# A change to a kernel

A Trainium2 kernel in raw Bass. Each change is traced through the code before it is run; then its result is given, and at the end why.

## The inputs

From the reference program:

~~~python
kernel_name = 'mk_xattn_ffn_d1_seqx_r8_f685d3'
~~~

The reference program's inputs, by name, type and shape:

~~~text
x: float32 [4, 256, 256]
ctx_512: float32 [4, 256, 64]
L0_xattn_Wq: float32 [64, 64]
L0_xattn_Wk: float32 [64, 64]
L0_xattn_gamma_raw: float32 []
L0_ffn_gate_w: float32 [8, 256]
L0_ffn_w1: float32 [8, 128, 256]
L0_ffn_w2: float32 [8, 256, 128]
L0_ffn_w3: float32 [8, 128, 256]
L0_ffn_ws1: float32 [128, 256]
L0_ffn_ws2: float32 [256, 128]
L0_ffn_ws3: float32 [128, 256]
~~~

## The kernel

This version passes the check below. Parts that the changes do not touch are left out, as marked.

~~~python
import concourse.bass as bass
from concourse import mybir
from contextlib import ExitStack
F32 = mybir.dt.float32
F32R = mybir.dt.float32r
ALU = mybir.AluOpType
ACT = mybir.ActivationFunctionType
P = 128
B = 4
N = 256
D = 256
DC = 64
HEADS = 4
T = N // P
KD = D // P
E = 8
INTER = 128
TOPK = int(N * 0.3)
SIM_SCALE = 1.0 / (float(DC // HEADS) ** 0.5 * HEADS)
LOWEST = -3.0e38
ROUNDS = (TOPK + 7) // 8
KTH = (TOPK - 1) % 8
WINDOW = 24
AIM = TOPK - WINDOW // 2 - 1
FIRST_PIVOT = 0.6
DENSITY = 118.0
FILL = 6
SLOTS = 1 + E // 2
def experts_of(slot):
    return [0] if slot == 0 else [2 * slot - 1, 2 * slot]
def attention_ffn(nc, x, ctxT, wqkT, gamma, gateT, w1t, w3t, w2t, ws1t, ws3t, ws2t, out):
    es = ExitStack()
    with es:
        def sb(name, shape, dt=F32):
            return es.enter_context(nc.sbuf_tensor(name, shape, dt))
        def pb(name):
            return es.enter_context(nc.psum_tensor(name, [P, 512], F32))
        def sem(name):
            return es.enter_context(nc.semaphore(name))
        x_sb = sb("x_sb", [P, B, T, D])
# ... lines 41 to 54 left out
        minus_half = sb("minus_half", [P, T])
        plus_half = sb("plus_half", [P, T])
        ones = sb("ones", [P, 1])
        above = sb("above", [P, T, WINDOW])
        euler = sb("euler", [P, T, E])
# ... lines 60 to 73 left out
        over = sb("over", [P, T, N])
        near = sb("near", [P, T, WINDOW])
        place = sb("place", [P, T, WINDOW])
        hit = sb("hit", [P, 1])
        hits = sb("hits", [1, 1], mybir.dt.int32)
        kth_pick = sb("kth_pick", [P, T, WINDOW])
        kth = sb("kth", [P, T])
        sig = [sb(f"sig{i}", [P, T, N]) for i in range(2)]
        masked = sb("masked", [P, T, N])
        st1 = sb("st1", [P, T, 6])
        mv1 = sb("mv1", [P, T, 2])
        var1 = sb("var1", [P, T])
        rs1 = sb("rs1", [P, T])
        c1 = sb("c1", [P, T])
        sc1 = sb("sc1", [P, T])
        mc1 = sb("mc1", [P, T])
        bi1 = sb("bi1", [P, T])
        ln1 = sb("ln1", [P, T, N])
        base = sb("base", [P, T, N])
        x1 = [sb(f"x1_{i}", [P, T, D]) for i in range(2)]
        st2 = sb("st2", [P, T, 6])
        mv2 = sb("mv2", [P, T, 2])
        var2 = sb("var2", [P, T])
        rs2 = sb("rs2", [P, T])
        z = sb("z", [P, T, D])
        z_hi = [sb(f"z_hi{i}", [P, KD, N], F32R) for i in range(2)]
        z_lo = [sb(f"z_lo{i}", [P, KD, N], F32R) for i in range(2)]
        lgx = sb("lgx", [P, T, E + FILL])
        lgT = sb("lgT", [2 * E, N])
        lgp = sb("lgp", [P, T, 2, E])
        lg8 = sb("lg8", [P, T, 8])
        take = sb("take", [P, T, 8])
        rest = sb("rest", [P, T, E + FILL])
        lgd = sb("lgd", [P, T, E])
# ... lines 108 to 120 left out
        fin = [sb(f"fin{b}", [P, T, D]) for b in range(B)]
        ps_a = pb("ps_a")
        ps_b = pb("ps_b")
        ps_h = [pb("ps_h0"), pb("ps_h1")]
        ps_u = [pb("ps_u0"), pb("ps_u1")]
        ps_c = pb("ps_c")
# ... lines 127 to 129 left out
        x_in = [sem(f"x_in{b}") for b in range(B)]
# ... lines 131 to 135 left out
        dve_self = sem("dve_self")
# ... lines 137 to 152 left out
        sim_ready = sem("sim_ready")
        sim_copied = sem("sim_copied")
        tanh_ready = sem("tanh_ready")
        sig_ready = sem("sig_ready")
        stats0_ready = sem("stats0_ready")
        step_ready = sem("step_ready")
        pivot_ready = sem("pivot_ready")
        hit_ready = sem("hit_ready")
        hits_ready = sem("hits_ready")
        fallback = [sem(f"fallback{b}") for b in range(B)]
        lgT_ready = sem("lgT_ready")
        lgT_copied = sem("lgT_copied")
        stats1_ready = sem("stats1_ready")
        norm1_done = sem("norm1_done")
        base_ready = sem("base_ready")
        masked_ready = sem("masked_ready")
        maskT_ready = sem("maskT_ready")
        x1_ready = sem("x1_ready")
        stats2_ready = sem("stats2_ready")
        rs2_ready = sem("rs2_ready")
        z_ready = sem("z_ready")
        zT_ready = sem("zT_ready")
        zhi_ready = sem("zhi_ready")
        zlo_ready = sem("zlo_ready")
        logits_ready = sem("logits_ready")
        lgd_ready = sem("lgd_ready")
        exp_ready = sem("exp_ready")
        comb_ready = sem("comb_ready")
        combT_ready = sem("combT_ready")
# ... lines 182 to 186 left out
        spread_ready = sem("spread_ready")
        gc_ready = sem("gc_ready")
        ghi_ready = sem("ghi_ready")
        glo_ready = sem("glo_ready")
        glo_last = sem("glo_last")
        down_done = sem("down_done")
        fin_ready = sem("fin_ready")
        out_done = sem("out_done")
        block = es.enter_context(nc.Block())
        @block.sync
        def _(sp):
            sp.dma_start(wqk_sb[:, :, :], wqkT).then_inc(ctx0_in, 16)
            sp.dma_start(ctx_sb[:, 0:N], ctxT[:, 0:N]).then_inc(ctx0_in, 16)
            sp.dma_start(x_sb[:, 0, :, :], x[0].rearrange("(t p) d -> p t d", p=P)).then_inc(x_in[0], 16)
            sp.dma_start(up_raw[:, 0, 0, :, :], ws1t).then_inc(w_in[0], 16)
            sp.dma_start(up_raw[:, 0, 1, :, :], ws3t).then_inc(w_in[0], 16)
            sp.dma_start(dn_raw[:, 0, :], ws2t).then_inc(w_in[0], 16)
            for s in range(1, SLOTS):
                e = 2 * s - 2
                sp.dma_start(up_raw[:, 1 + e:3 + e, 0, :, :], w1t[:, e:e + 2, :, :]).then_inc(w_in[s], 16)
                sp.dma_start(up_raw[:, 1 + e:3 + e, 1, :, :], w3t[:, e:e + 2, :, :]).then_inc(w_in[s], 16)
                sp.dma_start(dn_raw[:, 1 + e:3 + e, :], w2t[:, e:e + 2, :]).then_inc(w_in[s], 16)
                if s == 1:
                    sp.dma_start(ctx_sb[:, N:], ctxT[:, N:]).then_inc(ctx_in, 16)
            for b in range(1, B):
                sp.dma_start(x_sb[:, b, :, :], x[b].rearrange("(t p) d -> p t d", p=P)).then_inc(x_in[b], 16)
            for b in range(B):
                sp.wait_ge(fin_ready, b + 1)
                sp.dma_start(out[b].rearrange("(t p) d -> p t d", p=P), fin[b][:, :, :]).then_inc(out_done, 16)
            sp.wait_ge(out_done, 16 * B)
        @block.gpsimd
        def _(pool):
            done = [0]
            def link(ins):
                done[0] += 1
                ins.then_inc(pool_self, 1)
                pool.wait_ge(pool_self, done[0])
            def lower_up(s):
                a, z_ = 2 * s - 1, 2 * s + 1
                pool.wait_ge(w_hi, 2 * s + 1)
                nc.gpsimd.tensor_tensor(up_lo[:, a:z_], up_raw[:, a:z_], up_hi[:, a:z_].bitcast(F32),
                                        ALU.subtract).then_inc(up_lo_ready, 1)
            def lower_down(s):
                a, z_ = 2 * s - 1, 2 * s + 1
                pool.wait_ge(w_hi, 2 * s + 2)
                nc.gpsimd.tensor_tensor(dn_lo[:, a:z_], dn_raw[:, a:z_], dn_hi[:, a:z_].bitcast(F32),
                                        ALU.subtract).then_inc(dn_lo_ready, 1)
            def norm1(b):
                pool.wait_ge(stats1_ready, b + 1)
                link(nc.gpsimd.tensor_scalar(var1[:, :], mv1[:, :, 1], 1e-5, None, ALU.add))
                link(nc.gpsimd.tensor_tensor(rs1[:, :], var1[:, :], minus_half[:, :], ALU.pow))
                if b == 0:
                    pool.wait_ge(gamma_ready, 1)
                link(nc.gpsimd.tensor_scalar(c1[:, :], rs1[:, :], g_rest[:, 0:1], None, ALU.mult))
                nc.gpsimd.tensor_scalar(sc1[:, :], c1[:, :], 1.0, None, ALU.add)
                link(nc.gpsimd.tensor_tensor(mc1[:, :], mv1[:, :, 0], c1[:, :], ALU.mult))
                link(nc.gpsimd.tensor_scalar(bi1[:, :], mc1[:, :], -1.0, None, ALU.mult))
                for t in range(T):
                    last = nc.gpsimd.tensor_scalar(ln1[:, t, :], x_sb[:, b, t, :], sc1[:, t:t + 1],
                                                   bi1[:, t:t + 1], ALU.mult, ALU.add)
                last.then_inc(norm1_done, 1)
            def deviation(b):
                pool.wait_ge(stats0_ready, b + 1)
                link(nc.gpsimd.tensor_tensor(dev[:, :], mv0[:, :, 1], plus_half[:, :], ALU.pow))
                nc.gpsimd.tensor_scalar(step[:, :], dev[:, :], 1.0 / DENSITY, None, ALU.mult).then_inc(step_ready, 1)
            def sigmoid(b):
                pool.wait_ge(tanh_ready, b + 1)
                nc.gpsimd.tensor_scalar(sig[b % 2][:, :, :], sig[b % 2][:, :, :], g_quarter[:, 0:1], g_quarter[:, 0:1],
                                        ALU.mult, ALU.add).then_inc(sig_ready, 1)
            def add_masked(b):
                pool.wait_ge(norm1_done, b + 1)
                pool.wait_ge(masked_ready, T * (b + 1))
                nc.gpsimd.tensor_tensor(base[:, :, :], ln1[:, :, :], masked[:, :, :],
                                        ALU.add).then_inc(base_ready, 1)
            def norm2(b):
                pool.wait_ge(stats2_ready, b + 1)
                link(nc.gpsimd.tensor_scalar(var2[:, :], mv2[:, :, 1], 1e-5, None, ALU.add))
                nc.gpsimd.tensor_tensor(rs2[:, :], var2[:, :], minus_half[:, :], ALU.pow).then_inc(rs2_ready, 1)
            def exps(b):
                pool.wait_ge(lgd_ready, b + 1)
                nc.gpsimd.tensor_tensor(ex[:, :, :], euler[:, :, :], lgd[:, :, :], ALU.pow).then_inc(exp_ready, 1)
            def low_g(b, s):
                i = SLOTS * b + s
                w = N * len(experts_of(s))
                pool.wait_ge(ghi_ready, i + 1)
                nc.gpsimd.tensor_tensor(g_lo[i % 3][:, :w], gc[i % 2][:, :w], g_hi[i % 3][:, :w].bitcast(F32),
                                        ALU.subtract).then_inc(glo_ready, 1)
            nc.gpsimd.memset(plus_half[:, :], 0.5)
            nc.gpsimd.memset(minus_half[:, :], -0.5)
            nc.gpsimd.memset(ident[:, :], 0.0).then_inc(ident_ready, 1)
            pool.wait_ge(ident_ready, 1)
            nc.gpsimd.affine_select(out=ident[:, :], in_=ident[:, :], compare_op=ALU.not_equal, fill=1.0, base=0,
                                    pattern=[[-1, P]], channel_multiplier=1).then_inc(ident_ready, 1)
            nc.gpsimd.memset(ones[:, :], 1.0)
            nc.gpsimd.iota(above[:, :, :], pattern=[[0, T], [-1, WINDOW]], base=TOPK - 1, channel_multiplier=0,
                           allow_small_or_imprecise_dtypes=True).then_inc(above_ready, 1)
            nc.gpsimd.memset(euler[:, :, :], 2.718281828459045)
            nc.gpsimd.memset(lgx[:, :, :], LOWEST)
            nc.gpsimd.memset(take[:, :, :], LOWEST).then_inc(consts_ready, 1)
            link(nc.gpsimd.memset(pick[:, :, :], 0.0))
            for half in range(2):
                last = nc.gpsimd.affine_select(out=pick[:, :, :], in_=pick[:, :, :], compare_op=ALU.not_equal,
                                               fill=1.0, base=-E * half, pattern=[[-1, E], [0, P]],
                                               channel_multiplier=1)
# ... lines 291 to 304 left out
            for b in range(B):
# ... lines 306 to 328 left out
                if b + 2 < B:
                    norm1(b + 2)
        @block.scalar
        def _(act):
            nc.scalar.preload_act_table(ACT.Silu)
            act.dma_start(gamma_sb[:, :], gamma.partition_broadcast(P)).then_inc(gamma_in, 16)
            act.dma_start(gate_sb[:, :, :], gateT).then_inc(gate_in, 16)
            def upper_parts(s):
                ps = experts_of(s)
                a, z_ = ps[0], ps[-1] + 1
                act.wait_ge(w_in[s], 48)
                nc.scalar.activation(up_hi[:, a:z_], up_raw[:, a:z_], ACT.Copy).then_inc(w_hi, 1)
                nc.scalar.activation(dn_hi[:, a:z_], dn_raw[:, a:z_], ACT.Copy).then_inc(w_hi, 1)
            def copy_qk(b):
                act.wait_ge(qk_ready, b + 1)
                for a in range(2):
                    nc.scalar.activation(qkT[:, a, :], ps_b[a * DC:(a + 1) * DC, 0:N], ACT.Copy)\
                        .then_inc(qk_copied, 1)
            def copy_scores(b):
                v = ps_b[:, :].rearrange("p (t n) -> p t n", t=T)
                if b >= 2:
                    act.wait_ge(masked_ready, T * (b - 1))
                for t in range(T):
                    act.wait_ge(sim_ready, b + 1)
                    nc.scalar.activation(scores[b % 2][:, t, :], v[:, t, :], ACT.Copy).then_inc(sim_copied, 1)
                nc.scalar.activation(sig[b % 2][:, :, :], v, ACT.Tanh, scale=SIM_SCALE / 2).then_inc(tanh_ready, 1)
            def high_z(b):
                act.wait_ge(zT_ready, b + 1)
                if b >= 2:
                    act.wait_ge(u_ready, SLOTS * (b - 1))
                nc.scalar.activation(z_hi[b % 2][:, :, :], ps_b[:, :].rearrange("p (k n) -> p k n", k=KD),
                                     ACT.Copy).then_inc(zhi_ready, 1)
            def copy_logits(b):
                act.wait_ge(lgT_ready, b + 1)
                nc.scalar.activation(lgT[:, :], ps_a[0:2 * E, 0:N], ACT.Copy).then_inc(lgT_copied, 1)
            def copy_combT(b):
                act.wait_ge(combT_ready, b + 1)
                if b >= 1:
                    act.wait_ge(spread_ready, 4 * b)
                nc.scalar.activation(combT[:, :], ps_a[0:2 * E, 0:N], ACT.Copy).then_inc(combT_copied, 1)
            def silu(b, s):
                i = SLOTS * b + s
                w = N * len(experts_of(s))
                act.wait_ge(h_ready, i + 1)
                if i >= 2:
                    act.wait_ge(prod_ready, i - 1)
                nc.scalar.activation(sil[i % 2][:, :w], ps_h[i % 2][:, :w], ACT.Silu).then_inc(silu_ready, 1)
            def high_g(b, s):
                i = SLOTS * b + s
                w = N * len(experts_of(s))
                if s == 0:
                    act.wait_ge(prod_ready, i + 1)
                else:
                    act.wait_ge(gc_ready, 4 * b + s)
                if i >= 3:
                    act.wait_ge(down_done, i - 2)
                nc.scalar.activation(g_hi[i % 3][:, :w], gc[i % 2][:, :w], ACT.Copy).then_inc(ghi_ready, 1)
            copy_qk(0)
            copy_scores(0)
            act.wait_ge(gamma_in, 16)
            nc.scalar.activation(g_tanh[:, :], gamma_sb[:, :], ACT.Tanh, scale=0.5).then_inc(gamma_tanh, 1)
            upper_parts(0)
            copy_qk(1)
            upper_parts(1)
            copy_scores(1)
            act.wait_ge(gate_in, 16)
            nc.scalar.activation(gate_r[:, :, 0, :], gate_sb[:, :, :], ACT.Copy).then_inc(gate_hi, 1)
            upper_parts(2)
            act.wait_ge(pick_ready, 1)
            nc.scalar.activation(pick_r[:, :, :], pick[:, :, :], ACT.Copy).then_inc(pick_rounded, 1)
            upper_parts(3)
            upper_parts(4)
            high_z(0)
            for b in range(B):
                silu(b, 0)
                copy_logits(b)
                if b + 2 < B:
                    copy_qk(b + 2)
                high_g(b, 0)
                silu(b, 1)
                if b + 2 < B:
                    copy_scores(b + 2)
                silu(b, 2)
                silu(b, 3)
                copy_combT(b)
                high_g(b, 1)
                silu(b, 4)
                high_g(b, 2)
                high_g(b, 3)
                if b + 1 < B:
                    high_z(b + 1)
                high_g(b, 4)
        @block.vector
        def _(dve):
            done = [0]
            near_mark = [0] * T
            def link(ins):
                done[0] += 1
                ins.then_inc(dve_self, 1)
                dve.wait_ge(dve_self, done[0])
            def stats(src, st, mv, ready):
                for t in range(T):
                    last = nc.vector.bn_stats(st[:, t, :], src[:, t, :])
                link(last)
                for t in range(T):
                    last = nc.vector.bn_aggr(mv[:, t, :], st[:, t, :])
                last.then_inc(ready, 1)
            def norm1(b):
                dve.wait_ge(x_in[b], 16)
                if b >= 1:
                    dve.wait_ge(norm1_done, b)
                stats(x_sb[:, b], st1, mv1, stats1_ready)
            def above_pivot(b, n):
                for t in range(T):
                    last = nc.vector.tensor_scalar(over[:, t, :], scores[b % 2][:, t, :], pivot[n][:, t:t + 1], 0.0,
                                                   ALU.is_gt, ALU.add, accum_out=count[:, t:t + 1])
                return last
            def score_stats(b):
                for t in range(T):
                    dve.wait_ge(sim_copied, T * b + t + 1)
                    last = nc.vector.bn_stats(st0[:, t, :], scores[b % 2][:, t, :])
                link(last)
                for t in range(T):
                    last = nc.vector.bn_aggr(mv0[:, t, :], st0[:, t, :])
                last.then_inc(stats0_ready, 1)
            def first_pivot(b):
                dve.wait_ge(stats0_ready, b + 1)
                dve.wait_ge(step_ready, b + 1)
                link(nc.vector.scalar_tensor_tensor(pivot[0][:, :], dev[:, :], FIRST_PIVOT, mv0[:, :, 0],
                                                    ALU.mult, ALU.add))
                link(above_pivot(b, 0))
            def second_pivot(b):
                link(nc.vector.scalar_tensor_tensor(delta[:, :], count[:, :], float(AIM), step[:, :],
                                                    ALU.subtract, ALU.mult))
                link(nc.vector.tensor_tensor(pivot[1][:, :], pivot[0][:, :], delta[:, :], ALU.add))
                link(above_pivot(b, 1))
            def drop_above(b):
                link(nc.vector.scalar_tensor_tensor(left[:, :, :], over[:, :, :], LOWEST, scores[b % 2][:, :, :],
                                                    ALU.mult, ALU.add))
            def take_near(b, r):
                for t in range(T):
                    if r > 0:
                        dve.wait_ge(dve_self, near_mark[t])
                        nc.vector.match_replace(out=left[:, t, :], in_to_replace=near[:, t, 8 * r - 8:8 * r],
                                                in_values=left[:, t, :], imm_value=LOWEST).then_inc(dve_self, 1)
                        done[0] += 1
                        near_mark[t] = done[0]
                for t in range(T):
                    if r > 0:
                        dve.wait_ge(dve_self, near_mark[t])
                    nc.vector.max(near[:, t, 8 * r:8 * r + 8], left[:, t, :]).then_inc(dve_self, 1)
                    done[0] += 1
                    near_mark[t] = done[0]
            def pick_kth(b):
                dve.wait_ge(dve_self, near_mark[T - 1])
                dve.wait_ge(above_ready, 1)
                link(nc.vector.tensor_tensor(place[:, :, :], above[:, :, :],
                                             count[:, :].unsqueeze(2).broadcast_to([P, T, WINDOW]), ALU.is_equal))
                if b >= 1:
                    dve.wait_ge(hits_ready, b)
                nc.vector.tensor_reduce(hit[:, :], place[:, :, :], axis=mybir.AxisListType.XY, op=ALU.add)\
                    .then_inc(hit_ready, 1)
                last = nc.vector.tensor_tensor(kth_pick[:, :, :], near[:, :, :], place[:, :, :], ALU.mult)
                link(last)
                link(nc.vector.tensor_reduce(kth[:, :], kth_pick[:, :, :], axis=mybir.AxisListType.X, op=ALU.add))
            def check_hits(b):
                dve.wait_ge(hits_ready, b + 1)
                link(nc.vector.tensor_copy(hits[:, :], ps_a[0:1, 0:1]))
                all_hits = dve.value_load(hits[0:1, 0:1], min_val=0, max_val=N)
                with dve.If(all_hits < N):
                    n = 0
                    for r in range(ROUNDS):
                        src = scores[b % 2] if r == 0 else left
                        for t in range(T):
                            if r > 0:
                                dve.wait_ge(fallback[b], n - 1)
                            nc.vector.max(top8[:, t, :], src[:, t, :]).then_inc(fallback[b], 1)
                            n += 1
                        if r == ROUNDS - 1:
                            break
                        for t in range(T):
                            dve.wait_ge(fallback[b], n - 1)
                            nc.vector.match_replace(out=left[:, t, :], in_to_replace=top8[:, t, :],
                                                    in_values=src[:, t, :], imm_value=LOWEST)\
                                .then_inc(fallback[b], 1)
                            n += 1
                    dve.wait_ge(fallback[b], n)
                    nc.vector.tensor_copy(kth[:, :], top8[:, :, KTH]).then_inc(fallback[b], 1)
                    dve.wait_ge(fallback[b], n + 1)
            def mask(b):
                dve.wait_ge(sig_ready, b + 1)
                for t in range(T):
                    nc.vector.scalar_tensor_tensor(masked[:, t, :], scores[b % 2][:, t, :], kth[:, t:t + 1],
                                                   sig[b % 2][:, t, :], ALU.is_ge, ALU.mult).then_inc(masked_ready, 1)
            def lower_up0():
                dve.wait_ge(w_hi, 1)
                nc.vector.tensor_tensor(up_lo[:, 0], up_raw[:, 0], up_hi[:, 0].bitcast(F32),
                                        ALU.subtract).then_inc(up_lo0_ready, 1)
            def lower_down0():
                dve.wait_ge(w_hi, 2)
                nc.vector.tensor_tensor(dn_lo[:, 0], dn_raw[:, 0], dn_hi[:, 0].bitcast(F32),
                                        ALU.subtract).then_inc(dn_lo0_ready, 1)
            def residual1(b):
                dve.wait_ge(maskT_ready, b + 1)
                dve.wait_ge(base_ready, b + 1)
                if b >= 2:
                    dve.wait_ge(fin_ready, b - 1)
                nc.vector.tensor_tensor(x1[b % 2][:, :, :], base[:, :, :],
                                        ps_a[:, :].rearrange("p (t n) -> p t n", t=T), ALU.add).then_inc(x1_ready, 1)
                dve.wait_ge(x1_ready, b + 1)
                stats(x1[b % 2], st2, mv2, stats2_ready)
            def norm2(b):
                dve.wait_ge(rs2_ready, b + 1)
                dve.wait_ge(stats2_ready, b + 1)
                for t in range(T):
                    nc.vector.tensor_scalar(z[:, t, :], x1[b % 2][:, t, :], mv2[:, t, 0:1], rs2[:, t:t + 1],
                                            ALU.subtract, ALU.mult).then_inc(z_ready, 1)
            def low_z(b):
                dve.wait_ge(zhi_ready, b + 1)
                nc.vector.tensor_tensor(z_lo[b % 2][:, :, :], ps_b[:, :].rearrange("p (k n) -> p k n", k=KD),
                                        z_hi[b % 2][:, :, :].bitcast(F32), ALU.subtract).then_inc(zlo_ready, 1)
            def route_a(b):
                dve.wait_ge(logits_ready, b + 1)
                link(nc.vector.tensor_copy(lgp[:, :, :, :],
                                           ps_a[:, 0:T * 2 * E].rearrange("p (t a e) -> p t a e", t=T, a=2)))
                link(nc.vector.tensor_tensor(lgx[:, :, 0:E], lgp[:, :, 0, :], lgp[:, :, 1, :], ALU.add))
                for t in range(T):
                    last = nc.vector.max(lg8[:, t, :], lgx[:, t, 0:E])
                link(last)
                nc.vector.tensor_copy(take[:, :, 0:2], lg8[:, :, 0:2]).then_inc(dve_self, 1)
                done[0] += 1
                if b >= 1:
                    dve.wait_ge(exp_ready, b)
                nc.vector.tensor_tensor(lgd[:, :, :], lgx[:, :, 0:E], lg8[:, :, 0:1].broadcast_to([P, T, E]),
                                        ALU.subtract).then_inc(lgd_ready, 1)
                dve.wait_ge(dve_self, done[0])
                for t in range(T):
                    last = nc.vector.match_replace(out=rest[:, t, :], in_to_replace=take[:, t, :],
                                                   in_values=lgx[:, t, :], imm_value=LOWEST)
                link(last)
                link(nc.vector.tensor_tensor(chosen[:, :, :], lgx[:, :, 0:E], rest[:, :, 0:E], ALU.not_equal))
            def route_b(b):
                dve.wait_ge(exp_ready, b + 1)
                nc.vector.tensor_reduce(exs[:, :], ex[:, :, :], axis=mybir.AxisListType.X, op=ALU.add)\
                    .then_inc(dve_self, 1)
                done[0] += 1
                nc.vector.tensor_tensor(exc[:, :, :], ex[:, :, :], chosen[:, :, :], ALU.mult)
                dve.wait_ge(dve_self, done[0])
                link(nc.vector.reciprocal(exr[:, :], exs[:, :]))
                link(nc.vector.tensor_tensor(comb[:, :, :], exc[:, :, :],
                                             exr[:, :].unsqueeze(2).broadcast_to([P, T, E]), ALU.mult))
                link(nc.vector.tensor_copy(comb_r[:, :, 0, :], comb[:, :, :]))
                nc.vector.tensor_tensor(comb_r[:, :, 1, :], comb[:, :, :], comb_r[:, :, 0, :].bitcast(F32),
                                        ALU.subtract).then_inc(comb_ready, 1)
            def gate_values(b, s):
                i = SLOTS * b + s
                w = N * len(experts_of(s))
                dve.wait_ge(silu_ready, i + 1)
                dve.wait_ge(u_ready, i + 1)
                if s == 0:
                    if i >= 2:
                        dve.wait_ge(glo_ready, i - 1)
                    nc.vector.tensor_tensor(gc[i % 2][:, :w], sil[i % 2][:, :w], ps_u[i % 2][:, :w],
                                            ALU.mult).then_inc(prod_ready, 1)
                else:
                    if 4 * b + s > 2:
                        dve.wait_ge(gc_ready, 4 * b + max(s - 2, 0))
                    nc.vector.tensor_tensor(prod[i % 2][:, :w], sil[i % 2][:, :w], ps_u[i % 2][:, :w],
                                            ALU.mult).then_inc(prod_ready, 1)
            def weigh_values(b, s):
                i = SLOTS * b + s
                if i >= 2:
                    dve.wait_ge(glo_ready, i - 1)
                dve.wait_ge(prod_ready, i + 1)
                dve.wait_ge(spread_ready, 4 * b + s)
                nc.vector.tensor_tensor(gc[i % 2][:, :], prod[i % 2][:, :], ps_c[:, :], ALU.mult).then_inc(gc_ready, 1)
            def low_g(b, s):
                i = SLOTS * b + s
                dve.wait_ge(gc_ready, 4 * b + s)
                dve.wait_ge(ghi_ready, i + 1)
                nc.vector.tensor_tensor(g_lo[i % 3][:, :], gc[i % 2][:, :], g_hi[i % 3][:, :].bitcast(F32),
                                        ALU.subtract).then_inc(glo_last, 1)
            def residual2(b):
                dve.wait_ge(down_done, SLOTS * (b + 1))
                nc.vector.tensor_tensor(fin[b][:, :, :], x1[b % 2][:, :, :],
                                        ps_y[:, :].rearrange("p (t d) -> p t d", t=T), ALU.add).then_inc(fin_ready, 1)
            norm1(0)
            score_stats(0)
            dve.wait_ge(gamma_tanh, 1)
            nc.vector.tensor_scalar(g_rest[:, :], g_tanh[:, :], -0.5, 0.5, ALU.mult, ALU.add)
            nc.vector.tensor_scalar(g_quarter[:, :], g_tanh[:, :], 0.125, 0.125, ALU.mult, ALU.add)\
                .then_inc(gamma_ready, 1)
            lower_up0()
            first_pivot(0)
            second_pivot(0)
            drop_above(0)
            for r in range(WINDOW // 8):
                take_near(0, r)
            pick_kth(0)
            check_hits(0)
            mask(0)
            score_stats(1)
            dve.wait_ge(gate_hi, 1)
            nc.vector.tensor_tensor(gate_r[:, :, 1, :], gate_sb[:, :, :], gate_r[:, :, 0, :].bitcast(F32),
                                    ALU.subtract).then_inc(gate_ready, 1)
            residual1(0)
            first_pivot(1)
            norm2(0)
            second_pivot(1)
            low_z(0)
            drop_above(1)
            for b in range(B):
                if b + 1 < B:
                    take_near(b + 1, 0)
                gate_values(b, 0)
                if b + 1 < B:
                    take_near(b + 1, 1)
                if b == 0:
                    dve.wait_ge(consts_ready, 1)
                route_a(b)
                if b == 0:
                    lower_down0()
                    norm1(1)
                if b + 1 < B:
                    take_near(b + 1, 2)
                    pick_kth(b + 1)
                gate_values(b, 1)
                if b >= 1:
                    residual2(b - 1)
                if b + 1 < B:
                    check_hits(b + 1)
                route_b(b)
                if b + 1 < B:
                    mask(b + 1)
                gate_values(b, 2)
                weigh_values(b, 1)
                if b + 1 < B:
                    residual1(b + 1)
                gate_values(b, 3)
                weigh_values(b, 2)
                if b + 1 < B:
                    norm2(b + 1)
                weigh_values(b, 3)
                gate_values(b, 4)
                if b + 2 < B:
                    score_stats(b + 2)
                if b + 1 < B:
                    low_z(b + 1)
                weigh_values(b, 4)
                if b + 2 < B:
                    norm1(b + 2)
                    first_pivot(b + 2)
                    second_pivot(b + 2)
                    drop_above(b + 2)
            low_g(B - 1, SLOTS - 1)
            residual2(B - 1)
        @block.tensor
        def _(pe):
            def keep_warm(n):
                pe.wait_ge(ident_ready, 2)
                for _ in range(n):
                    nc.tensor.matmul(ps_y[:, 0:P], ident[:, :], ident[:, :], start=True, stop=True)
            def project(b):
                if b == 0:
                    pe.wait_ge(ctx0_in, 32)
                else:
                    pe.wait_ge(ctx_in, 16)
                    pe.wait_ge(tanh_ready, b)
                    if b >= 2:
                        pe.wait_ge(zlo_ready, b - 1)
                nc.tensor.matmul(ps_b[:, 0:N], wqk_sb[:, :, :].rearrange("p a c -> p (a c)"),
                                 ctx_sb[:, b * N:(b + 1) * N], start=True, stop=True).then_inc(qk_ready, 1)
            def similar(b):
                pe.wait_ge(qk_copied, 2 * b + 2)
                for t in range(T):
                    last = nc.tensor.matmul(ps_b[:, t * N:(t + 1) * N], qkT[:, 0, t * P:(t + 1) * P], qkT[:, 1, :],
                                            start=True, stop=True)
                last.then_inc(sim_ready, 1)
            def sum_hits(b):
                if b >= 1:
                    pe.wait_ge(lgd_ready, b)
                pe.wait_ge(ident_ready, 2)
                pe.wait_ge(above_ready, 1)
                pe.wait_ge(hit_ready, b + 1)
                nc.tensor.matmul(ps_a[0:1, 0:1], ones[:, :], hit[:, :], start=True, stop=True).then_inc(hits_ready, 1)
            def transpose_masked(b):
                for t in range(T):
                    pe.wait_ge(masked_ready, T * b + t + 1)
                    for j in range(T):
                        last = nc.tensor.transpose(ps_a[:, j * N + t * P:j * N + (t + 1) * P],
                                                   masked[:, t, j * P:(j + 1) * P], ident[:, :])
                last.then_inc(maskT_ready, 1)
            def transpose_z(b):
                pe.wait_ge(tanh_ready, min(b + 2, B))
                for t in range(T):
                    pe.wait_ge(z_ready, T * b + t + 1)
                    for k in range(KD):
                        last = nc.tensor.transpose(ps_b[:, k * N + t * P:k * N + (t + 1) * P],
                                                   z[:, t, k * P:(k + 1) * P], ident[:, :])
                last.then_inc(zT_ready, 1)
            def logits(b):
# ... lines 730 to 732 left out
                pe.wait_ge(zlo_ready, b + 1)
                pe.wait_ge(x1_ready, b + 1)
                n = 0
                for zz in (z_hi, z_lo):
                    for k in range(KD):
                        last = nc.tensor.matmul(ps_a[0:2 * E, 0:N], gate_r[:, k, :, :].rearrange("p a e -> p (a e)"),
                                                zz[b % 2][:, k, :], start=(n == 0), stop=(n == 2 * KD - 1))
                        n += 1
                last.then_inc(lgT_ready, 1)
            def transpose_logits(b):
                pe.wait_ge(lgT_copied, b + 1)
                for t in range(T):
                    last = nc.tensor.transpose(ps_a[:, t * 2 * E:(t + 1) * 2 * E], lgT[:, t * P:(t + 1) * P],
                                               ident[0:2 * E, 0:2 * E])
                last.then_inc(logits_ready, 1)
            def transpose_comb(b):
                pe.wait_ge(comb_ready, b + 1)
                for t in range(T):
                    last = nc.tensor.transpose(ps_a[0:2 * E, t * P:(t + 1) * P],
                                               comb_r[:, t, :, :].rearrange("p a e -> p (a e)").bitcast(F32),
                                               ident[:, :])
                last.then_inc(combT_ready, 1)
            def up(b, s):
                i = SLOTS * b + s
                if s == 0:
                    pe.wait_ge(zhi_ready, b + 1)
                if b == 0:
                    pe.wait_ge(w_hi, 2 * s + 2)
                    if s == 0:
                        pe.wait_ge(up_lo0_ready, 1)
                    else:
                        pe.wait_ge(up_lo_ready, s)
                if i >= 2:
                    pe.wait_ge(silu_ready, i - 1)
                    pe.wait_ge(prod_ready, i - 1)
                for a, (bank, ready) in enumerate(((ps_h, h_ready), (ps_u, u_ready))):
                    for n, e in enumerate(experts_of(s)):
                        dst = bank[i % 2][:, n * N:(n + 1) * N]
                        m = 0
                        for w, zz in ((up_hi, z_hi), (up_lo, z_hi), (up_hi, z_lo)):
                            if zz is z_lo:
                                pe.wait_ge(zlo_ready, b + 1)
                            for k in range(KD):
                                last = nc.tensor.matmul(dst, w[:, e, a, k, :], zz[b % 2][:, k, :],
                                                        start=(m == 0), stop=(m == 3 * KD - 1))
                                m += 1
                    last.then_inc(ready, 1)
            def spread(b, s):
                if s == 1:
                    pe.wait_ge(combT_copied, b + 1)
                if b == 0 and s == 1:
                    pe.wait_ge(pick_rounded, 1)
                if b > 0 or s > 1:
                    pe.wait_ge(gc_ready, 4 * b + s - 1)
                for n in range(2):
                    last = nc.tensor.matmul(ps_c[:, n * N:(n + 1) * N], pick_r[:, 2 * s - 2 + n, :], combT[:, :],
                                            start=True, stop=True)
                last.then_inc(spread_ready, 1)
            def down(b, s):
                i = SLOTS * b + s
                if s == 0 and b >= 1:
                    pe.wait_ge(fin_ready, b)
                if b == 0 and s == 0:
                    pe.wait_ge(dn_lo0_ready, 1)
                elif b == 0:
                    pe.wait_ge(dn_lo_ready, s)
                pe.wait_ge(ghi_ready, i + 1)
                if i == SLOTS * B - 1:
                    pe.wait_ge(glo_last, 1)
                else:
                    pe.wait_ge(glo_ready, i + 1)
                for n, e in enumerate(experts_of(s)):
                    for t in range(T):
                        tok = slice(n * N + t * P, n * N + (t + 1) * P)
                        for m, (g, w) in enumerate(((g_hi, dn_hi), (g_hi, dn_lo), (g_lo, dn_hi))):
                            last = nc.tensor.matmul(ps_y[:, t * D:(t + 1) * D], g[i % 3][:, tok], w[:, e, :],
                                                    start=(s == 0 and t == 0 and m == 0),
                                                    stop=(s == SLOTS - 1 and n == 1 and m == 2),
                                                    skip_group_check=True)
                last.then_inc(down_done, 1)
# ... lines 813 to 823 left out
            for b in range(B):
                up(b, 0)
                logits(b)
                if b >= 1:
                    down(b - 1, 3)
                if b + 2 < B:
                    project(b + 2)
                transpose_logits(b)
                up(b, 1)
                if b + 2 < B:
                    similar(b + 2)
                if b >= 1:
                    down(b - 1, 4)
                up(b, 2)
                if b + 1 < B:
                    sum_hits(b + 1)
                up(b, 3)
                transpose_comb(b)
                down(b, 0)
                spread(b, 1)
                if b + 1 < B:
                    transpose_masked(b + 1)
                up(b, 4)
                spread(b, 2)
                down(b, 1)
                spread(b, 3)
# ... lines 850 to 855 left out
def kernel(**inputs):
# ... lines 857 to 860 left out
    def up_layout(w):
        e = w.shape[0]
        return w.transpose(2, 0, 1).reshape(KD, P, e, INTER).transpose(1, 2, 0, 3)
# ... lines 864 to 878 left out
    args = [nc.dram_tensor(k, v.shape, mybir.dt.from_np(v.dtype), kind="ExternalInput").ap()
            for k, v in arrays.items()]
    args.append(nc.dram_tensor("out_x", (B, N, D), F32, kind="ExternalOutput").ap())
# ... lines 882 to 885 left out
~~~

## The check

Each version is built for the chip and then run in the instruction-level simulator with its race detector on. The run must end, and the outputs must be finite and agree with the reference within bounds. A version can fail by a data race, a semaphore race, a deadlock, NaN or inf, wrong values, a read of memory that it has not written, or a refusal by the build. The simulator fills memory that was never written with NaN and refuses most reads of bytes that still belong to an earlier tile.

## Change 1, to the kernel above

~~~diff
--- before.py
+++ after.py
@@ -80,8 +80,8 @@
         kth = sb("kth", [P, T])
         sig = [sb(f"sig{i}", [P, T, N]) for i in range(2)]
         masked = sb("masked", [P, T, N])
-        st1 = sb("st1", [P, T, 6])
-        mv1 = sb("mv1", [P, T, 2])
+        st1 = [sb(f"st1_{i}", [P, T, 6]) for i in range(2)]
+        mv1 = [sb(f"mv1_{i}", [P, T, 2]) for i in range(2)]
         var1 = sb("var1", [P, T])
         rs1 = sb("rs1", [P, T])
         c1 = sb("c1", [P, T])
@@ -95,6 +95,8 @@
         mv2 = sb("mv2", [P, T, 2])
         var2 = sb("var2", [P, T])
         rs2 = sb("rs2", [P, T])
+        mr2 = sb("mr2", [P, T])
+        bi2 = sb("bi2", [P, T])
         z = sb("z", [P, T, D])
         z_hi = [sb(f"z_hi{i}", [P, KD, N], F32R) for i in range(2)]
         z_lo = [sb(f"z_lo{i}", [P, KD, N], F32R) for i in range(2)]
@@ -198,6 +200,7 @@
             sp.dma_start(wqk_sb[:, :, :], wqkT).then_inc(ctx0_in, 16)
             sp.dma_start(ctx_sb[:, 0:N], ctxT[:, 0:N]).then_inc(ctx0_in, 16)
             sp.dma_start(x_sb[:, 0, :, :], x[0].rearrange("(t p) d -> p t d", p=P)).then_inc(x_in[0], 16)
+            sp.dma_start(x_sb[:, 1, :, :], x[1].rearrange("(t p) d -> p t d", p=P)).then_inc(x_in[1], 16)
             sp.dma_start(up_raw[:, 0, 0, :, :], ws1t).then_inc(w_in[0], 16)
             sp.dma_start(up_raw[:, 0, 1, :, :], ws3t).then_inc(w_in[0], 16)
             sp.dma_start(dn_raw[:, 0, :], ws2t).then_inc(w_in[0], 16)
@@ -208,7 +211,7 @@
                 sp.dma_start(dn_raw[:, 1 + e:3 + e, :], w2t[:, e:e + 2, :]).then_inc(w_in[s], 16)
                 if s == 1:
                     sp.dma_start(ctx_sb[:, N:], ctxT[:, N:]).then_inc(ctx_in, 16)
-            for b in range(1, B):
+            for b in range(2, B):
                 sp.dma_start(x_sb[:, b, :, :], x[b].rearrange("(t p) d -> p t d", p=P)).then_inc(x_in[b], 16)
             for b in range(B):
                 sp.wait_ge(fin_ready, b + 1)
@@ -233,13 +236,13 @@
                                         ALU.subtract).then_inc(dn_lo_ready, 1)
             def norm1(b):
                 pool.wait_ge(stats1_ready, b + 1)
-                link(nc.gpsimd.tensor_scalar(var1[:, :], mv1[:, :, 1], 1e-5, None, ALU.add))
+                link(nc.gpsimd.tensor_scalar(var1[:, :], mv1[b % 2][:, :, 1], 1e-5, None, ALU.add))
                 link(nc.gpsimd.tensor_tensor(rs1[:, :], var1[:, :], minus_half[:, :], ALU.pow))
                 if b == 0:
                     pool.wait_ge(gamma_ready, 1)
                 link(nc.gpsimd.tensor_scalar(c1[:, :], rs1[:, :], g_rest[:, 0:1], None, ALU.mult))
                 nc.gpsimd.tensor_scalar(sc1[:, :], c1[:, :], 1.0, None, ALU.add)
-                link(nc.gpsimd.tensor_tensor(mc1[:, :], mv1[:, :, 0], c1[:, :], ALU.mult))
+                link(nc.gpsimd.tensor_tensor(mc1[:, :], mv1[b % 2][:, :, 0], c1[:, :], ALU.mult))
                 link(nc.gpsimd.tensor_scalar(bi1[:, :], mc1[:, :], -1.0, None, ALU.mult))
                 for t in range(T):
                     last = nc.gpsimd.tensor_scalar(ln1[:, t, :], x_sb[:, b, t, :], sc1[:, t:t + 1],
@@ -261,7 +264,9 @@
             def norm2(b):
                 pool.wait_ge(stats2_ready, b + 1)
                 link(nc.gpsimd.tensor_scalar(var2[:, :], mv2[:, :, 1], 1e-5, None, ALU.add))
-                nc.gpsimd.tensor_tensor(rs2[:, :], var2[:, :], minus_half[:, :], ALU.pow).then_inc(rs2_ready, 1)
+                link(nc.gpsimd.tensor_tensor(rs2[:, :], var2[:, :], minus_half[:, :], ALU.pow))
+                link(nc.gpsimd.tensor_tensor(mr2[:, :], mv2[:, :, 0], rs2[:, :], ALU.mult))
+                nc.gpsimd.tensor_scalar(bi2[:, :], mr2[:, :], -1.0, None, ALU.mult).then_inc(rs2_ready, 1)
             def exps(b):
                 pool.wait_ge(lgd_ready, b + 1)
                 nc.gpsimd.tensor_tensor(ex[:, :, :], euler[:, :, :], lgd[:, :, :], ALU.pow).then_inc(exp_ready, 1)
@@ -352,6 +357,12 @@
                     act.wait_ge(sim_ready, b + 1)
                     nc.scalar.activation(scores[b % 2][:, t, :], v[:, t, :], ACT.Copy).then_inc(sim_copied, 1)
                 nc.scalar.activation(sig[b % 2][:, :, :], v, ACT.Tanh, scale=SIM_SCALE / 2).then_inc(tanh_ready, 1)
+            def norm2(b):
+                act.wait_ge(x1_ready, b + 1)
+                act.wait_ge(rs2_ready, b + 1)
+                for t in range(T):
+                    nc.scalar.activation(z[:, t, :], x1[b % 2][:, t, :], ACT.Identity, bias=bi2[:, t:t + 1],
+                                         scale=rs2[:, t:t + 1]).then_inc(z_ready, 1)
             def high_z(b):
                 act.wait_ge(zT_ready, b + 1)
                 if b >= 2:
@@ -398,6 +409,7 @@
             nc.scalar.activation(pick_r[:, :, :], pick[:, :, :], ACT.Copy).then_inc(pick_rounded, 1)
             upper_parts(3)
             upper_parts(4)
+            norm2(0)
             high_z(0)
             for b in range(B):
                 silu(b, 0)
@@ -414,6 +426,8 @@
                 high_g(b, 1)
                 silu(b, 4)
                 high_g(b, 2)
+                if b + 1 < B:
+                    norm2(b + 1)
                 high_g(b, 3)
                 if b + 1 < B:
                     high_z(b + 1)
@@ -435,9 +449,9 @@
                 last.then_inc(ready, 1)
             def norm1(b):
                 dve.wait_ge(x_in[b], 16)
-                if b >= 1:
-                    dve.wait_ge(norm1_done, b)
-                stats(x_sb[:, b], st1, mv1, stats1_ready)
+                if b >= 2:
+                    dve.wait_ge(norm1_done, b - 1)
+                stats(x_sb[:, b], st1[b % 2], mv1[b % 2], stats1_ready)
             def above_pivot(b, n):
                 for t in range(T):
                     last = nc.vector.tensor_scalar(over[:, t, :], scores[b % 2][:, t, :], pivot[n][:, t:t + 1], 0.0,
@@ -537,12 +551,6 @@
                                         ps_a[:, :].rearrange("p (t n) -> p t n", t=T), ALU.add).then_inc(x1_ready, 1)
                 dve.wait_ge(x1_ready, b + 1)
                 stats(x1[b % 2], st2, mv2, stats2_ready)
-            def norm2(b):
-                dve.wait_ge(rs2_ready, b + 1)
-                dve.wait_ge(stats2_ready, b + 1)
-                for t in range(T):
-                    nc.vector.tensor_scalar(z[:, t, :], x1[b % 2][:, t, :], mv2[:, t, 0:1], rs2[:, t:t + 1],
-                                            ALU.subtract, ALU.mult).then_inc(z_ready, 1)
             def low_z(b):
                 dve.wait_ge(zhi_ready, b + 1)
                 nc.vector.tensor_tensor(z_lo[b % 2][:, :, :], ps_b[:, :].rearrange("p (k n) -> p k n", k=KD),
@@ -613,6 +621,7 @@
                 nc.vector.tensor_tensor(fin[b][:, :, :], x1[b % 2][:, :, :],
                                         ps_y[:, :].rearrange("p (t d) -> p t d", t=T), ALU.add).then_inc(fin_ready, 1)
             norm1(0)
+            norm1(1)
             score_stats(0)
             dve.wait_ge(gamma_tanh, 1)
             nc.vector.tensor_scalar(g_rest[:, :], g_tanh[:, :], -0.5, 0.5, ALU.mult, ALU.add)
@@ -633,7 +642,6 @@
                                     ALU.subtract).then_inc(gate_ready, 1)
             residual1(0)
             first_pivot(1)
-            norm2(0)
             second_pivot(1)
             low_z(0)
             drop_above(1)
@@ -648,16 +656,15 @@
                 route_a(b)
                 if b == 0:
                     lower_down0()
-                    norm1(1)
+                gate_values(b, 1)
                 if b + 1 < B:
                     take_near(b + 1, 2)
                     pick_kth(b + 1)
-                gate_values(b, 1)
                 if b >= 1:
                     residual2(b - 1)
+                route_b(b)
                 if b + 1 < B:
                     check_hits(b + 1)
-                route_b(b)
                 if b + 1 < B:
                     mask(b + 1)
                 gate_values(b, 2)
@@ -666,8 +673,6 @@
                     residual1(b + 1)
                 gate_values(b, 3)
                 weigh_values(b, 2)
-                if b + 1 < B:
-                    norm2(b + 1)
                 weigh_values(b, 3)
                 gate_values(b, 4)
                 if b + 2 < B:
@@ -835,9 +840,9 @@
                 if b >= 1:
                     down(b - 1, 4)
                 up(b, 2)
+                up(b, 3)
                 if b + 1 < B:
                     sum_hits(b + 1)
-                up(b, 3)
                 transpose_comb(b)
                 down(b, 0)
                 spread(b, 1)
~~~

### Trace

1. Diff, in order.
- `st1`, `mv1` become lists of two; new `mr2`, `bi2` of shape [P, T].
- SP: the `x_sb[:, 1]` load moves ahead of the slot-0 weights; the later loop starts at 2 (`x_in[1]` still gets 16 once).
- Pool `norm1`: reads `mv1[b % 2]`.
- Pool `norm2`: links `rs2`, adds `mr2`, `bi2`; `rs2_ready` moves to `bi2`.
- ACT: new `norm2(b)` writes `z`, increments `z_ready`; called before `high_z(0)` and between `high_g(b, 2)` and `high_g(b, 3)`.
- DVE: `norm1` waits `norm1_done >= b - 1` from b = 2; `norm2` and its calls removed; `norm1(1)` moved to the start; `gate_values(b, 1)` moved before `take_near(b + 1, 2)`; `route_b(b)` moved before `check_hits(b + 1)`.
- PE: `sum_hits(b + 1)` moved after `up(b, 3)`; it writes `ps_a[0:1, 0:1]`.

2. Two-slot `st1`/`mv1`: can DVE overwrite a slot Pool still reads? b = 0 and 1 use slots 0 and 1 with no earlier user. b = 2 waits `norm1_done >= 1`; that increment is on the last `ln1` of Pool `norm1(0)`, behind links covering both reads of `mv1[0]`. b = 3 waits for 2, which covers slot 1. Inside `stats`, `link(last)` stands between bn_stats and bn_aggr; the increment rides on the last bn_aggr. `norm1(1)` at the start waits only `x_in[1] >= 16`, and its single DMA precedes everything on SP that needs compute. Closed by `dve.wait_ge(norm1_done, b - 1)`.

3. Pool `norm2`: `rs2` is linked before `mr2`, `mr2` is linked before `bi2`, and `bi2` carries `rs2_ready`. Thus at `rs2_ready >= b + 1` both `rs2` and `bi2` are written, and the reads of `mv2` are finished. All operands are SBUF, so Pool may take them.

4. ACT `norm2(b)`: result is `rs2 * x1 - mean * rs2`, the same normalisation as the removed one. The Trainium skill's ScalarE page states that an ACTIVATE computes func(scale * in + bias) with scale and bias allowed as [128,1] per-partition pointers; `bi2[:, t:t + 1]` and `rs2[:, t:t + 1]` have that form. `x1` is covered by `x1_ready >= b + 1`. The removed DVE wait on `stats2_ready` is implied by Pool's wait.

Does anything overwrite these operands early? `z` for b + 1 is written after ACT's own `high_z(b)`, which waited `zT_ready >= b + 1`, so PE has read `z`. `rs2`/`bi2` for b + 1 need `stats2_ready = b + 2`, from `residual1(b + 1)`, which follows DVE `low_z(b)`; that waited `zhi_ready >= b + 1`, which lies behind `zT_ready` and both `z_ready` increments. `mv2` is covered by the same chain. `x1[b % 2]` is rewritten two batches later. Closed.

5. Can ACT's new position deadlock? `norm2(b + 1)` needs `residual1(b + 1)`, which on DVE stands before `weigh_values(b, 2)`; `high_g(b, 2)` needs that later value anyway. The Pool loop order is partly left out, but the old DVE `norm2(b + 1)` already stood before `weigh_values(b, 3)`, hence Pool's `norm2(b + 1)` could not stand behind `low_g(b, 3)` in the passing version. For batch 0, `norm2(0)` on ACT stands after all `upper_parts`, so no weight increment is held back; DVE then waits only at `low_z(0)`. No cycle here.

6. Does moving `sum_hits(b + 1)` behind `up(b, 3)` deadlock? `up(0, 3)` has i = 3 and waits `silu_ready >= 2`, `prod_ready >= 2`. The second product is `gate_values(0, 1)`, now before `pick_kth(1)` and `check_hits(1)`. For b = 1, i = 8 waits 7, the product of `gate_values(1, 1)`, again ahead of `check_hits(2)`. `gate_values(b, 1)` needs `up(b, 1)`, already ahead on PE, and `silu(b, 1)`, whose predecessors need `gate_values(b, 0)` and `project(b + 2)`. No cycle.

7. Is `ps_a` safe when `sum_hits(b + 1)` writes it? It waits `lgd_ready >= b + 1`; in `route_a(b)` the copy of the logits out of `ps_a` is linked before `lgd`. Closed for the write.

8. Who protects `ps_a[0:1, 0:1]` from the end of `sum_hits(b + 1)` until `check_hits(b + 1)` reads it? The read is `link(nc.vector.tensor_copy(hits[:, :], ps_a[0:1, 0:1]))` after `dve.wait_ge(hits_ready, b + 2)`. The next PE instruction after `sum_hits` is `transpose_comb(b)`, which writes `ps_a[0:2 * E, t * P:(t + 1) * P]`: partitions 0 to 15, columns 0 to 255, including element [0, 0]. Its only wait is `pe.wait_ge(comb_ready, b + 1)`.

Old order on DVE: `check_hits(b + 1)`, then `route_b(b)`. The copy was linked before anything in `route_b`, so `comb_ready` implied the hits had been read. New order: `route_b(b)` ends with the `comb_ready` increment, and only then comes `check_hits(b + 1)`.

Values for b = 0: `hit_ready` becomes 2 in `pick_kth(1)`; DVE goes on to `route_b(0)`, `comb_ready` becomes 1, then waits `hits_ready >= 2`. PE runs `sum_hits(1)`, `hits_ready` becomes 2, then `comb_ready >= 1` releases `transpose_comb(0)`. Both the DVE copy and the PE transpose are now free.

9. Does any other wait order them? ACT `copy_combT(b)` comes after the transposes. `spread` and `down` come after on PE. `hits_ready` orders the copy after `sum_hits` only; no semaphore that PE waits on is raised after the copy and before `transpose_comb`. The later `transpose_masked(b + 1)` waits on `masked_ready`, behind `check_hits`, but is too late. The pair is unordered for b = 0, 1 and 2. The Trainium skill's PSUM page adds that a TensorE write and a VectorE access to one bank and quadrant at once is itself a collision error, and here even the bytes agree. The copy may also collide with nothing and simply read a routing weight in place of the count.

10. Remaining places. `gate_values(b, 1)` and `residual2(b - 1)` keep their own waits. `route_b(b)` earlier needs `exp_ready`; Pool cannot hold `exps(b)` behind `add_masked(b + 1)`, since `mask(b + 1)` followed `route_b(b)` before too. SBUF growth is under two hundred bytes per partition.

11. Weighing: one fault was found, certain in structure from the first loop trip: the hits cell is overwritten by `transpose_comb` with nothing ordering it after the DVE read. A replaced count could at worst send DVE into its exact fallback or skip it, so wrong values are secondary. No deadlock precedes it. The forecast is a data race on `ps_a` at b = 0.

Verdict before the run: it fails with a data race (chance of passing: 4 in 100).

### Result

The version failed with a data race.

~~~text
PsumBankConflict: PSUM bank conflict (core 0): DVE READ(ps_a) and the earlier PE WRITE(ps_a) both use PSUM bank 0, partitions 0-31, and nothing orders them: the earlier instruction is PE instruction #129 and engine DVE is only synchronized with PE instructions through #127.
Prior Instruction I-1634 :  PE Matmult out=[dt.float32@ps_a_set+128:[[512, 16], [1, 128]]] in=[dt.float32@ident_set:[[128, 128], [1, 128]], dt.float32@comb_r_set+16:[[32, 128], [1, 16]]] start_tensor_calc=True stop_tensor_calc=True is_transpose=True tile_size=(128, 32) tile_position=(0, 0)  update:S[combT_ready]++1
Current Instruction I-779 : DVE TensorCopy wait:S[hits_ready]>=2 out=[dt.int32@hits_set:[[1, 1], [1, 1]]] in=[dt.float32@ps_a_set:[[512, 1], [1, 1]]]  update:S[dve_self]++1
~~~

## Trying a fix

Steps 8 and 9 found this fault. The message is its b = 0 case: PE instruction #129, a transpose of `comb_r` updating `combT_ready`, against the DVE copy into `hits` that waits only `hits_ready` >= 2, so DVE is synchronized with PE only through #127.

~~~diff
--- before.py
+++ after.py
@@ -713,4 +713,5 @@
                 if b >= 1:
                     pe.wait_ge(lgd_ready, b)
+                    pe.wait_ge(combT_copied, b)
                 pe.wait_ge(ident_ready, 2)
                 pe.wait_ge(above_ready, 1)
@@ -842,7 +843,7 @@
                 up(b, 2)
                 up(b, 3)
+                transpose_comb(b)
                 if b + 1 < B:
                     sum_hits(b + 1)
-                transpose_comb(b)
                 down(b, 0)
                 spread(b, 1)
~~~

The sum now follows `transpose_comb(b)` and ACT's copy of it, and the next `ps_a` write, `transpose_masked(b + 1)`, waits for `masked_ready`, raised after the DVE copy of the hits. DVE keeps `route_b(b)` first, so `comb_ready` needs no hit count; `copy_combT(b)` needs only products through `gate_values(b, 1)`, so no cycle shows. The remaining risk is a left-out Pool order or a second race that this one hid. Chance of passing: 86 in 100.

The patched version passed the check.

The run confirms that with `sum_hits(b + 1)` behind `transpose_comb(b)` and `combT_copied`, the check finds no race and the run ends; the patched version was not run on a chip. This cures the fault and keeps both DVE swaps. It gives up the chance to form the count while `route_b(b)` and ACT's copy still run. Another place to mend is the cell of the count: it would have to lie in another bank or another group of 32 partitions, since another column of the same bank and partitions still conflicts.

## Why change 1 failed

The message applies this rule: two engines that use one PSUM bank in the same group of 32 partitions, here 0-31, need an order between them. In the passing kernel `check_hits(b + 1)` stood before `route_b(b)`, so its linked copy had finished before `comb_ready` could rise.

A run on a chip can go wrong: the Trainium skill's PSUM page says such an overlap raises `PSUM_COLLISION` and mostly gives the reader wrong data, and a late read returns a transposed weight in place of the count.

The trace in hindsight. Steps 8 and 9 decided it.

Step 8's "Its only wait is" `comb_ready` holds.

Step 9's "The copy may also collide with nothing and simply read a routing weight in place of the count" holds as a possibility: the code allows it (not run).

Step 11's "or skip it" goes too far for a late read: the routing weight that `transpose_comb` leaves in the cell is at most 1, below `N`, so it sends DVE into the fallback and cannot skip it.

Steps 5 and 10 rested on the partly omitted Pool loop and inferred its order from the old DVE order. The patched version keeps the ACT normalisation, the two-slot statistics and `route_b(b)` ahead of `check_hits(b + 1)`, and its pass supports all three.

To carry over. When two calls on one engine are swapped, check whether another engine's wait on the second call's semaphore was also the only thing ordering its conflicting access after the first call's: in SBUF to the same bytes, in PSUM to the same bank and group of 32 partitions.
